# A change to a kernel

A Trainium2 kernel in raw Bass. Each change is traced through the code before it is run; then its result is given, and at the end why.

## The inputs

From the reference program:

~~~python
kernel_name = 'mk_decoder_preln_d1_seqx_r4_0e5453'
~~~

The reference program's inputs, by name, type and shape:

~~~text
x: float32 [8, 512, 256]
ctx_1024: float32 [8, 512, 256]
L0_attn_W_A: float32 [16, 256]
L0_attn_W_V: float32 [256, 256]
L0_attn_W_O: float32 [256, 256]
L0_attn_b_O: float32 [256]
L0_xattn_WK: float32 [256, 256]
L0_xattn_WV: float32 [256, 256]
L0_xattn_WQ: float32 [256, 256]
L0_ffn_router_w: float32 [256, 16]
L0_ffn_wg_r: float32 [16, 256, 64]
L0_ffn_wu_r: float32 [16, 256, 64]
L0_ffn_wd_r: float32 [16, 64, 256]
L0_ffn_wg_s: float32 [2, 256, 128]
L0_ffn_wu_s: float32 [2, 256, 128]
L0_ffn_wd_s: float32 [2, 128, 256]
~~~

## The kernel

This version passes the check below. Parts that the changes do not touch are left out, as marked.

~~~python
from contextlib import ExitStack
import concourse.bass as bass
from concourse import mybir
P = 128
ALU = mybir.AluOpType
ACT = mybir.ActivationFunctionType
AX = mybir.AxisListType
F32 = mybir.dt.float32
F16 = mybir.dt.float16
BF16 = mybir.dt.bfloat16
U32 = mybir.dt.uint32
I32 = mybir.dt.int32
B, S, E = 8, 512, 256
H, D = 16, 16
NE, MR = 16, 64
C = S // P
K2 = E // P
# ... lines 18 to 24 left out
SLOTS = 3
X_H = 256.0
X_W = 64.0
X_Z = 4096.0
X_V = 16.0
X_MIX = 64.0
# ... lines 31 to 34 left out
X_MID = 16.0
TURNED = ["mix.0", "mix.1", "combT", "h2.0", "h2.1", "pt0", "pt1", "pt2", "pt3", "h3.0", "h3.1", "h1.0", "h1.1", "none"]
SCORE = ["z", "g0", "g1", "g2", "s0", "s1", "g3", "s2", "g4", "s3", "g5", "g6", "g7", "g8", "g9", "none"]
# ... lines 38 to 45 stand in the diff
        self.sem, self.per_round, self.before = sem, per_round, before
    def at(self, n, count):
        return n * self.per_round + (count + self.before)
class Banks:
    def __init__(self, order, banks, ready, taken):
# ... lines 51 to 54 left out
        self.ready, self.taken = Signal(ready, n, n), Signal(taken, n, n)
    def bank(self, use):
        return self.banks[self.order.index(use) % 2]
    def is_ready(self, it, use):
        return self.ready.at(it, self.order.index(use) + 1)
    def was_ready(self, it, use):
        return self.ready.at(it, self.order.index(use) + 1 - len(self.order))
    def is_taken(self, it, use):
        return self.taken.at(it, self.order.index(use) + 1)
    def is_free(self, it, use):
        return self.taken.at(it, self.order.index(use) - 1)
    def reach(self, eng, signal, it, use=None):
        key = (id(eng), signal is self.ready)
        at = self.reached.get(key, 0)
        to = len(self.order) if use is None else self.order.index(use)
        if to > at:
            eng.wait_ge(signal.sem, signal.at(it, at))
            eng.sem_inc(signal.sem, to - at)
        self.reached[key] = 0 if use is None else to + 1
    def fill(self, pe, it, use):
        self.reach(pe, self.ready, it, use)
        pe.wait_ge(self.taken.sem, self.is_free(it, use))
    def take(self, dve, it, use):
        self.reach(dve, self.taken, it, use)
    def begin(self, eng, signal, use):
        eng.sem_inc(signal.sem, self.order.index(use))
        self.reached[(id(eng), signal is self.ready)] = self.order.index(use)
def three_passes(pe, out, stationary, moving, start, stop, **kw):
    pe.matmul(out, stationary[0], moving[0], start=start, stop=False, **kw)
    pe.matmul(out, stationary[0], moving[1], start=False, stop=False, **kw)
    return pe.matmul(out, stationary[1], moving[0], start=False, stop=stop, **kw)
def decoder_layer(nc, x, ctxT, wa, wv, wo, bo, wq, wk, wvx, rw, gu_s, wd_s, gu_r, wd_r, out):
    with ExitStack() as ctx:
        def sb(name, shape, dt=F32):
            return ctx.enter_context(nc.sbuf_tensor(name, shape, dt))
        def bank(name, shape=(P, 512), dt=F32):
            return ctx.enter_context(nc.psum_tensor(name, list(shape), dt))
        def sem(name):
            return ctx.enter_context(nc.semaphore(name))
        def sig(name, per_batch, before=0):
# ... lines 95 to 102 left out
        w_r = sb("w_r", [P, 2, K2, NE], F16)
# ... lines 104 to 115 left out
        x_bo = sb("x_bo", [P, C, E])
# ... lines 117 to 127 left out
        cT_in = sb("cT_in", [P, K2, S])
# ... lines 129 to 133 left out
        x_res = sb("x_res", [P, C, E])
# ... lines 135 to 145 left out
        h3T = sb("h3T", [P, 2, K2, S], F16)
        logit = sb("logit", [P, C, NE])
# ... lines 148 to 164 left out
        mid = sb("mid", [P, 2, SLOTS, S], F16)
# ... lines 166 to 184 left out
        pieces = [(n, slice(None), slice(None)) for n in range(names.index("gu_r"))]
        pieces += [(names.index("gu_r"), slice(k, k + 1), slice(at, at + NR // 2))
                   for k in range(K2) for at in range(0, NR, NR // 2)]
        pieces += [(names.index("wd_r"), slice(at, at + PAIRS // 2), slice(None)) for at in range(0, PAIRS, PAIRS // 2)]
        borrowed = {"gu_s": (x_out, 0), "wd_s": (h3, 0), "wo": (h3, 2), "wvx": (x_res, 0)}
        stage = sb("stage", [P, sum(k * n for name, _, _, k, n in loads if name not in borrowed)])
        staged, at = {}, 0
        for name, _, _, k, n in loads:
            if name in borrowed:
                buffer, c = borrowed[name]
                flat = buffer[:, c:c + k * n // E].rearrange("p c e -> p (c e)")
            else:
                flat = stage[:, at:at + k * n]
# ... lines 198 to 212 stand in the diff
        wide = bank("wide", [P, 2, 512])
        comb_dram = nc.dram_tensor("comb_scratch", [NE, S], F32, kind="Internal").ap()
        q_dram = nc.dram_tensor("q_scratch", [B, P, 2 * K2 * S], F16, kind="Internal").ap()
        v_dram = nc.dram_tensor("v_scratch", [B, P, 2 * C * E], F16, kind="Internal").ap()
        z_dram = nc.dram_tensor("z_scratch", [B, 2 * H, ZROW], F16, kind="Internal").ap()
# ... lines 218 to 222 left out
        qk_lo = sem("qk_lo")
        const_made = sem("const_made")
        pads_stored = sem("pads_stored")
# ... lines 226 to 232 stand in the diff
        toep_loaded = sig("toep_loaded", 32)
        y_stored = sig("y_stored", 16, 16)
        stats_done = [sig(f"stats_done{n}", 1) for n in range(3)]
# ... lines 236 to 240 left out
        c_hi = sig("c_hi", K2)
        c_split = sig("c_split", K2)
        ctx_ready = sig("ctx_ready", UNITS)
        ctx_hi = sig("ctx_hi", UNITS)
        ctx_taken = sig("ctx_taken", UNITS)
# ... lines 246 to 277 left out
        def hold(eng, signal, value):
            eng.wait_ge(signal.sem, value)
            eng.sem_inc(held[eng.engine], 1)
        def backwards(row):
            return row.rearrange("p (c t) -> p c t", t=P)[:, :, ::-1]
        def parts(t, *index):
            return [t[(slice(None), a, *index)] for a in range(2)]
        def iterations(eng, iteration, start=1):
            if start <= 0:
# ... lines 287 to 293 stand in the diff
            iteration(B + 1, False, False, True, False)
        def context_unit(n, u, half):
            if u < K2:
                return pairs[n][0][:, half, u], X_Q / X_QK
            return (pairs[n][1][:, half, 2 * (u - K2):2 * (u - K2) + 2].rearrange("p c e -> p (c e)"), X_VX / X_W)
        block = ctx.enter_context(nc.Block())
        @block.sync
        def _(sp):
            def load_x(b):
                sp.wait_ge(h_ready[0].sem, h_ready[0].at(b, 0))
                sp.wait_ge(x_biased.sem, x_biased.at(b, 0))
# ... lines 305 to 318 stand in the diff
            load_x(0)
            for n, (name, src, _, _, _) in enumerate(loads):
                sp.dma_start(staged[name], src.rearrange("(k p) n -> p k n", p=P)).then_inc(w_loaded[n], 16)
                if name == "wk":
                    load_context(0)
                    sp.dma_start(b_o[:], bo.partition_broadcast(P)).then_inc(bo_loaded, 16)
                if name == "wo":
                    sp.wait_ge(const_made, 1)
                    sp.dma_start(z_dram.rearrange("b r s -> (b r) s")[:, 0:PAD].rearrange("(n p) s -> p n s", p=P),
# ... lines 328 to 334 stand in the diff
                                 z_parts[:]).then_inc(z_stored.sem, 16)
                if d:
                    sp.wait_ge(turned.taken.sem, turned.is_taken(it, "combT"))
                    sp.dma_start(comb_dram, combT[:]).then_inc(comb_stored.sem, 16)
                    sp.wait_ge(comb_stored.sem, comb_stored.at(it - 2, 16))
                    for at in range(0, PAIRS, PAIRS // 2):
                        for g in range(2):
                            rows_of = bass.AP(comb_dram.tensor, comb_dram.offset + (2 * at + g) * S,
                                              [[0, MR], [2 * S, PAIRS // 2], [1, S]])
                            sp.dma_start(comb_rows[MR * g:MR * g + MR, at:at + PAIRS // 2], rows_of)\
                                .then_inc(comb_loaded[2 * at // PAIRS].sem, 16)
                if f and m and not d:
                    load_context(5)
                if f:
                    sp.wait_ge(z_stored.sem, z_stored.at(it, 16))
                    if not m:
                        sp.wait_ge(pads_stored, 16)
                    if m:
                        sp.wait_ge(mix_ready.sem, mix_ready.at(it - 1, 2))
                    for a in range(2):
                        src = z_dram[it, a * H:(a + 1) * H, PAD - P + 1:ZROW]
                        skewed = bass.AP(src.tensor, src.offset, [[1, P], [ZROW, H], [1, S]])
                        sp.dma_start(toep[:, a], skewed).then_inc(toep_loaded.sem, 16)
                if f and not m:
                    load_context(2)
                    load_context(3)
                    store_context(1)
                    load_context(4)
                if n and m:
# ... lines 364 to 376 stand in the diff
                    sp.wait_ge(y_taken.sem, y_taken.at(it - 2, 1))
                    sp.dma_start(out[it - 2].rearrange("(c p) e -> p c e", p=P), x_out[:]).then_inc(y_stored.sem, 16)
            iteration(0, True, False, False, True)
            iteration(1, True, True, False, True)
            sp.wait_ge(w_lo, len(pieces))
            iterations(sp, iteration, 2)
            sp.wait_ge(y_stored.sem, y_stored.at(B, 0))
        @block.gpsimd
        def _(pool):
# ... lines 386 to 389 left out
            pool.iota(expert_no_i[:], pattern=[[1, NE]], base=0, channel_multiplier=0).then_inc(const_made, 1)
# ... lines 391 to 401 left out
            def reciprocal_deviation(b, n):
                hold(pool, aggr_done[n], aggr_done[n].at(b, 1))
                pool.tensor_scalar(var_eps[n][:], mean_var[n][:, :, 1], EPS, X_H ** -2, ALU.add,
                                   ALU.mult).then_inc(eps_added[n].sem, 1)
                pool.wait_ge(eps_added[n].sem, eps_added[n].at(b, 1))
                pool.tensor_tensor(rstd[n][:], var_eps[n][:], minus_half[:], ALU.pow).then_inc(rstd_done[n].sem, 1)
            def part_mid(b, j):
                pool.wait_ge(mid_hi.sem, mid_hi.at(b, j + 1))
                pool.tensor_tensor(mid[:, 1, j % SLOTS], gated[:, j % SLOTS], mid[:, 0, j % SLOTS],
                                   ALU.subtract).then_inc(mid_split.sem, 1)
            def add_bias(b):
                pool.wait_ge(bo_loaded, 16)
                for c in range(C):
                    last = pool.tensor_tensor(x_bo[:, c], x_in[:, c], b_o[:], ALU.add)
                last.then_inc(x_biased.sem, 1)
# ... lines 417 to 425 stand in the diff
                if f and not d:
                    part_context_columns(2 * m)
                if f:
                    if m:
                        pool.wait_ge(z_stored.sem, z_stored.at(it, 0))
                    hold(pool, score.taken, score.is_taken(it, "z"))
                    pool.tensor_scalar(z_norm[:], z_exp[:], z_rsum[:], X_Z, ALU.mult, ALU.mult)\
                        .then_inc(z_scaled.sem, 1)
                    hold(pool, z_scaled, z_scaled.at(it, 1))
                    pool.tensor_copy(z_parts[:, 0], z_norm[:]).then_inc(z_scaled.sem, 1)
                    pool.wait_ge(z_scaled.sem, z_scaled.at(it, 2))
                    pool.tensor_tensor(z_parts[:, 1], z_norm[:], z_parts[:, 0], ALU.subtract).then_inc(z_split.sem, 1)
                if d:
# ... lines 439 to 444 stand in the diff
                    part_context_columns(3)
                if m:
                    reciprocal_deviation(it - 1, 1)
                if f and m:
                    pool.wait_ge(rows.taken.sem, rows.is_taken(it, "o2"))
                    add_bias(it)
                for j in range(MID):
                    if d and j:
# ... lines 453 to 463 stand in the diff
        @block.scalar
        def _(act):
            act.sem_inc(mix_taken.sem, 2)
            act.sem_inc(y_stored.sem, 16)
            def part_weights(some):
                for i in some:
# ... lines 470 to 472 left out
                    act.activation(dst[:, 0, k, at], staged[name][:, k, at], ACT.Copy, scale=X_W).then_inc(w_hi, 1)
            def part_product():
                for k in range(K2):
                    act.wait_ge(qk_product, k + 1)
                    act.activation(w_qk[:, 0, k], wide[:, k, 0:E], ACT.Copy,
                                   scale=X_QK / (X_W * X_W * 16)).then_inc(qk_hi, 1)
            def part_turned(it, b, dst, hi, use, scale=1.0, reverse=False):
                for k in range(K2):
                    act.wait_ge(turned.ready.sem, turned.is_ready(it, f"{use}.{k}"))
                    src = turned.bank(f"{use}.{k}")[:]
                    act.activation(dst[:, 0, k], backwards(src) if reverse else src, ACT.Copy,
                                   scale=scale).then_inc(hi.sem, 1)
            def take_mix(b, g):
                act.wait_ge(mix_ready.sem, mix_ready.at(b, g + 1))
                act.activation(mix[:, :, P * g:P * g + P].rearrange("p c (h d) -> p h c d", d=D),
                               wide[:, g].rearrange("p (h c d) -> p h c d", c=C, d=D),
                               ACT.Copy, scale=X_MIX / (X_Z * X_V)).then_inc(mix_taken.sem, 1)
            def part_values(it, b, c):
                act.wait_ge(rows.ready.sem, rows.is_ready(it, f"v{c}"))
# ... lines 492 to 505 stand in the diff
                    act.activation(dst, wide[:, u % 2], ACT.Copy, scale=scale).then_inc(ctx_hi.sem, 1)
            def exp_scores(it, b, c):
                act.wait_ge(score_maxed.sem, score_maxed.at(b, c + 1))
                n = P * (c + 1)
                act.activation(prob[:, c % 2, 0:n], score.bank(f"s{c}")[:, 0:n], ACT.Exp, bias=s_bias[:, c:c + 1],
                               scale=1 / (X_Q * X_H), accum_out=s_sum[:, c:c + 1]).then_inc(prob_ready.sem, 1)
            def part_prob(it, b, c):
                act.wait_ge(turned.ready.sem, turned.is_ready(it, f"pt{c}"))
                n = P * (c + 1)
                act.activation(probT[:, 0, c % 2, 0:n], turned.bank(f"pt{c}")[:, 0:n], ACT.Copy,
                               scale=X_P).then_inc(probT_hi.sem, 1)
            def tanh(it, b, j):
                act.wait_ge(mid_split.sem, mid_split.at(b, j + 1 - SLOTS))
                act.wait_ge(score.ready.sem, score.is_ready(it, f"g{j}"))
                act.activation(gated[:, j % SLOTS], score.bank(f"g{j}")[:], ACT.Tanh,
                               scale=0.5 / (X_H * X_W)).then_inc(tanh_done.sem, 1)
# ... lines 522 to 528 stand in the diff
                    part_weights(range(12, 14))
                    part_context(1, (2, 3))
                    part_weights(range(14, len(pieces)))
                if f:
                    act.wait_ge(z_maxed.sem, z_maxed.at(it, 2))
                    act.activation(z_exp[:], backwards(score.bank("z")[0:H, :]), ACT.Exp, bias=z_bias[:],
                                   scale=D ** -0.5 / (X_H * X_W), accum_out=z_sum[:]).then_inc(z_exped.sem, 1)
                if first:
                    part_context_columns(3)
# ... lines 538 to 547 left out
                if first:
                    act.wait_ge(ctx_stored[1], 32)
# ... lines 550 to 553 left out
                if f and not m:
                    part_context_columns(1)
                    part_weights(range(MIDDLE, 10))
                    part_context(0, (0, 1))
# ... lines 558 to 568 stand in the diff
                    part_context_columns(4)
                if m:
                    part_turned(it, it - 1, h2T, h2T_hi, "h2")
                    exp_scores(it, it - 1, 0)
# ... lines 573 to 580 stand in the diff
                            exp_scores(it, it - 1, j - 1)
# ... lines 582 to 589 stand in the diff
                    part_mid(it - 2, MID - 1)
                if n:
                    part_turned(it, it + 1, h1T, h1T_hi, "h1", reverse=True)
                if f and not m:
                    part_context_columns(2)
# ... lines 595 to 598 left out
            part_context_columns(0)
            iteration(0, True, False, False, True)
            iterations(act, iteration)
        @block.vector
        def _(dve):
            turned.begin(dve, turned.taken, "h1.0")
            for banks in (score, rows):
                dve.sem_inc(banks.taken.sem, len(banks.order))
# ... lines 607 to 609 left out
            def part_weights(some):
                for i in some:
# ... lines 612 to 614 left out
                    dve.scalar_tensor_tensor(dst[:, 1, k, at], staged[name][:, k, at], X_W, dst[:, 0, k, at],
                                             ALU.mult, ALU.subtract).then_inc(w_lo, 1)
            def part_product():
                for k in range(K2):
                    dve.wait_ge(qk_hi, k + 1)
                    dve.scalar_tensor_tensor(w_qk[:, 1, k], wide[:, k, 0:E], X_QK / (X_W * X_W * 16), w_qk[:, 0, k],
                                             ALU.mult, ALU.subtract).then_inc(qk_lo, 1)
            def statistics(n, src, blocks):
                for c in blocks:
                    last = dve.bn_stats(stats[n][:, c], src[:, c])
                return last
# ... lines 626 to 631 left out
            def normalise(b, it, n, src, dst, first=False):
                if not first:
                    dve.wait_ge(turned.ready.sem, turned.was_ready(it, f"h{n + 1}.1"))
# ... lines 635 to 639 left out
            def part_turned(it, b, dst, hi, use, reverse=False):
                for k in range(K2):
# ... lines 642 to 644 left out
                    dve.tensor_tensor(dst[:, 1, k], backwards(src) if reverse else src, dst[:, 0, k],
                                      ALU.subtract).then_inc(turned.taken.sem, 1)
            def part_values(it, b, c):
                rows.take(dve, it, f"v{c}")
                dve.wait_ge(val_hi.sem, val_hi.at(b, c // 2 + 1))
                dve.scalar_tensor_tensor(val[:, 1, c:c + 2].rearrange("p c e -> p (c e)"), rows.bank(f"v{c}")[:],
                                         X_V / (X_H * X_W), val[:, 0, c:c + 2].rearrange("p c e -> p (c e)"),
                                         ALU.mult, ALU.subtract).then_inc(rows.taken.sem, 1)
            def part_context(n, units):
                for u in units:
                    dve.wait_ge(ctx_hi.sem, ctx_hi.at(n, u + 1))
                    hi, scale = context_unit(n, u, 0)
                    lo, _ = context_unit(n, u, 1)
                    dve.scalar_tensor_tensor(lo, wide[:, u % 2], scale, hi, ALU.mult,
                                             ALU.subtract).then_inc(ctx_taken.sem, 1)
            def score_max(it, b, c):
                score.take(dve, it, f"s{c}")
                dve.wait_ge(score.ready.sem, score.is_ready(it, f"s{c}"))
                dve.reduce_max(s_nmax[:, c:c + 1], score.bank(f"s{c}")[:, 0:P * (c + 1)], AX.X,
                               negate=True).then_inc(row_max.sem, 1)
                dve.wait_ge(row_max.sem, row_max.at(b, c + 1))
                dve.tensor_scalar(s_bias[:, c:c + 1], s_nmax[:, c:c + 1], 1 / (X_Q * X_H), None,
                                  ALU.mult).then_inc(score_maxed.sem, 1)
            def score_sum(it, b, c):
                dve.wait_ge(prob_ready.sem, prob_ready.at(b, c + 1))
                dve.tensor_scalar(s_scaled[:, c:c + 1], s_sum[:, c:c + 1], X_P * X_VX, None,
                                  ALU.mult).then_inc(prob_scaled.sem, 1)
                dve.wait_ge(prob_scaled.sem, prob_scaled.at(b, c + 1))
                dve.reciprocal(s_rsum[:, c:c + 1], s_scaled[:, c:c + 1]).then_inc(score.taken.sem, 1)
            def part_prob(it, b, c):
# ... lines 675 to 677 left out
                dve.scalar_tensor_tensor(probT[:, 1, c % 2, 0:n], turned.bank(f"pt{c}")[:, 0:n], X_P,
                                         probT[:, 0, c % 2, 0:n], ALU.mult, ALU.subtract).then_inc(turned.taken.sem, 1)
            def attended(it, c):
                rows.take(dve, it, f"p{c}")
                dve.wait_ge(score.taken.sem, score.is_taken(it, f"s{c}"))
                dve.wait_ge(rows.ready.sem, rows.is_ready(it, f"p{c}"))
                dve.scalar_tensor_tensor(x_res[:, c], rows.bank(f"p{c}")[:, 0:E], s_rsum[:, c:c + 1], x_res[:, c],
                                         ALU.mult, ALU.add).then_inc(rows.taken.sem, 1)
            def gate(it, b, j):
# ... lines 687 to 690 left out
                dve.scalar_tensor_tensor(to, to, 1.0, score.bank(f"g{j}")[:], ALU.add,
                                         ALU.mult).then_inc(score.taken.sem, 1)
                dve.wait_ge(score.taken.sem, score.is_taken(it, f"g{j}"))
                if j >= NSH:
                    loaded = comb_loaded[2 * (j - NSH) // PAIRS]
                    dve.wait_ge(loaded.sem, loaded.at(b, 32))
                    dve.tensor_tensor(to, to, comb_rows[:, j - NSH], ALU.mult).then_inc(opened.sem, 1)
                    dve.wait_ge(opened.sem, opened.at(b, j - NSH + 1))
                dve.wait_ge(rows.ready.sem, rows.is_ready(it, f"u{j}"))
                dve.scalar_tensor_tensor(to, to, X_MID / (2 * (X_H * X_W) ** 2), rows.bank(f"u{j}")[:], ALU.mult,
                                         ALU.mult).then_inc(rows.taken.sem, 1)
                dve.wait_ge(rows.taken.sem, rows.is_taken(it, f"u{j}"))
                dve.sem_inc(gated_done.sem, 1)
            def route(it, b):
                rows.take(dve, it, "logit")
                dve.wait_ge(rows.ready.sem, rows.is_ready(it, "logit"))
                dve.tensor_scalar(logit[:], rows.bank("logit")[:, 0:C * NE].rearrange("p (c e) -> p c e", c=C),
                                  1 / (X_H * X_W), None, ALU.mult).then_inc(rows.taken.sem, 1)
# ... lines 709 to 721 left out
            def weigh(b):
# ... lines 723 to 726 left out
                dve.scalar_tensor_tensor(w_den[:], l_sum[:], 1e-9, w_one[:], ALU.mult, ALU.add).then_inc(weighed.sem, 1)
# ... lines 728 to 730 left out
                dve.tensor_tensor(w_2[:], w_1[:], e2[:], ALU.mult).then_inc(weighed.sem, 1)
                dve.wait_ge(weighed.sem, weighed.at(b, 6))
                for c in range(C):
                    dve.tensor_scalar(comb1[:, c], expert_no[:], top_f[:, c, 0:1], w_1[:, c:c + 1],
                                      ALU.is_equal, ALU.mult)
                    last = dve.tensor_scalar(comb2[:, c], expert_no[:], top_f[:, c, 1:2], w_2[:, c:c + 1],
                                             ALU.is_equal, ALU.mult)
# ... lines 738 to 740 left out
            def take_comb(it):
                turned.take(dve, it, "combT")
                dve.wait_ge(turned.ready.sem, turned.is_ready(it, "combT"))
                dve.tensor_copy(combT[:], turned.bank("combT")[0:NE, :]).then_inc(turned.taken.sem, 1)
# ... lines 745 to 751 stand in the diff
                    part_weights(range(12, 14))
                    part_context(1, (2, 3))
                    part_weights(range(14, len(pieces)))
                if f:
                    score.take(dve, it, "z")
                    dve.wait_ge(score.ready.sem, score.is_ready(it, "z"))
                    dve.reduce_max(z_nmax[:], score.bank("z")[0:H, :], AX.X, negate=True).then_inc(z_maxed.sem, 1)
                    dve.wait_ge(z_maxed.sem, z_maxed.at(it, 1))
                    dve.tensor_scalar(z_bias[:], z_nmax[:], D ** -0.5 / (X_H * X_W), None,
                                      ALU.mult).then_inc(z_maxed.sem, 1)
                if d:
                    route(it, it - 2)
                    if not m:
                        score.take(dve, it, "g0")
                        rows.take(dve, it, "u0")
                if f:
                    dve.wait_ge(z_exped.sem, z_exped.at(it, 1))
                    dve.reciprocal(z_rsum[:], z_sum[:]).then_inc(score.taken.sem, 1)
# ... lines 770 to 777 left out
                if f and not m:
# ... lines 779 to 782 left out
                    part_context(0, (0, 1))
                    part_weights(range(10, 11))
                    part_context(0, (2, 3))
                    part_weights(range(11, 12))
                if d and m:
                    take_comb(it)
                if d:
                    gate(it, it - 2, 0)
# ... lines 791 to 808 stand in the diff
                    part_context(2, (0, 1))
                if m:
                    normalise(it - 1, it, 1, x_res, h2)
                if first:
                    part_context(2, (2, 3))
                if d:
# ... lines 815 to 823 stand in the diff
                    if m:
                        at = j - AHEAD
                        if not d and at < C:
# ... lines 827 to 829 left out
                        if 0 <= at - 2 < C - 1:
                            hold(dve, rows.taken, rows.is_taken(it, f"p{at - 2}"))
                            statistics(2, x_res, [at - 2])
                        if d and at < C:
                            part_prob(it, it - 1, at)
                        if j - 1 < C:
                            score_max(it, it - 1, j - 1)
                            score_sum(it, it - 1, j - 1)
# ... lines 838 to 874 left out
        def _(pe):
            turned.begin(pe, turned.ready, "h1.0")
            for banks in (score, rows):
                pe.sem_inc(banks.ready.sem, len(banks.order))
            pe.wait_ge(const_made, 9)
            def turn(it, use, src):
                for k in range(K2):
# ... lines 882 to 885 left out
                    last.then_inc(turned.ready.sem, 1)
            def project(it, use, src, w):
# ... lines 888 to 893 left out
                last.then_inc(rows.ready.sem, 1)
            def context(n, units):
                if 0 in units:
                    pe.wait_ge(c_split.sem, c_split.at(n, K2))
                for u in units:
                    if ctx_taken.at(n, u - 1) > 0:
                        pe.wait_ge(ctx_taken.sem, ctx_taken.at(n, u - 1))
                    for c in range(2):
                        for k in range(K2):
                            if u < K2:
                                if c:
                                    continue
                                last = three_passes(pe, wide[:, u], parts(w_qk, k, slice(P * u, P * u + P)),
                                                    parts(cTs[n % 2], k, slice(None)), start=(k == 0),
                                                    stop=(k == K2 - 1))
                            else:
                                at = P * (2 * (u - K2) + c)
                                last = three_passes(pe, wide[:, u % 2, E * c:E * c + E],
                                                    parts(cTs[n % 2], k, slice(at, at + P)),
                                                    parts(w_vx, k, slice(None)), start=(k == 0), stop=(k == K2 - 1))
                    last.then_inc(ctx_ready.sem, 1)
            def toeplitz(it, b, g):
                if g == 0:
                    pe.wait_ge(toep_loaded.sem, toep_loaded.at(b, 32))
                    pe.wait_ge(rows.taken.sem, rows.is_taken(it - 1, "v2"))
# ... lines 919 to 927 left out
            def scores(it, c):
# ... lines 929 to 934 left out
                pe.matmul(to[:, n - P:n], ident16[:], future[:], start=False, stop=True,
                          skip_group_check=True).then_inc(score.ready.sem, 1)
            def turn_probs(it, b, c):
# ... lines 938 to 942 left out
                last.then_inc(turned.ready.sem, 1)
            def attend(it, c):
                rows.fill(pe, it, f"p{c}")
                pe.wait_ge(turned.taken.sem, turned.is_taken(it, f"pt{c}"))
# ... lines 947 to 949 left out
                last.then_inc(rows.ready.sem, 1)
            def gate_up(it, j):
                for at, banks, use in ((0, score, f"g{j}"), (P, rows, f"u{j}")):
                    banks.fill(pe, it, use)
                    for k in range(K2):
                        last = three_passes(pe, banks.bank(use)[:],
                                            parts(w_gu, k, slice(2 * P * j + at, 2 * P * j + at + P)),
                                            parts(h3T, k, slice(None)), start=(k == 0), stop=(k == K2 - 1))
                    last.then_inc(banks.ready.sem, 1)
            def turn_comb(it):
                turned.fill(pe, it, "combT")
                pe.wait_ge(weighed.sem, weighed.at(it - 2, 8))
                for c in range(C):
                    last = pe.transpose(turned.bank("combT")[0:NE, P * c:P * c + P], comb[:, c], ident[:])
                last.then_inc(turned.ready.sem, 1)
            def down(b, j):
                pe.wait_ge(mid_split.sem, mid_split.at(b, j + 1))
                for c in range(C):
                    last = three_passes(pe, wide[:, c // 2, E * (c % 2):E * (c % 2) + E],
                                        parts(mid, j % SLOTS, slice(P * c, P * c + P)), parts(w_d, j, slice(None)),
# ... lines 970 to 984 stand in the diff
                    score.fill(pe, it, "z")
                    pe.wait_ge(turned.taken.sem, turned.is_taken(it - 1, "h1.1"))
                    for k in range(K2):
                        last = three_passes(pe, score.bank("z")[0:H, :], parts(w_a, k, slice(None)),
# ... lines 989 to 995 stand in the diff
                    project(it, "v0", h1T, w_v)
                if m:
                    pe.wait_ge(mix_taken.sem, mix_taken.at(it - 1, 2))
# ... lines 999 to 1001 left out
                if f and not m:
                    context(0, range(UNITS))
# ... lines 1004 to 1007 left out
                if m:
                    pe.wait_ge(turned.taken.sem, turned.is_taken(it, "mix.1"))
                    project(it, "o0", mixT, w_o)
# ... lines 1011 to 1019 stand in the diff
                if d and not m:
                    pe.wait_ge(y_taken.sem, y_taken.at(it - 2, 0))
                    down(it - 2, 0)
                if first:
                    context(2, range(UNITS))
# ... lines 1025 to 1029 left out
                if m:
                    pe.wait_ge(ctx_loaded.sem, ctx_loaded.at(it - 1, 0))
                    if first:
                        pe.wait_ge(ctx_taken.sem, ctx_taken.at(0, UNITS))
                    pe.wait_ge(turned.taken.sem, turned.is_taken(it, "h2.1"))
# ... lines 1035 to 1065 left out
                if f and not m:
                    context(1, range(UNITS))
                for banks in (turned, score, rows):
                    banks.reach(pe, banks.ready, it)
            pe.wait_ge(h_ready[0].sem, h_ready[0].at(0, 1))
            turn(-1, "h1", h1)
            turned.reach(pe, turned.ready, -1)
            pe.wait_ge(w_lo, EARLY)
            for n in range(K2):
                for k in range(K2):
                    last = three_passes(pe, wide[:, n, 0:E], parts(w_q, k, slice(P * n, P * n + P)),
                                        parts(w_k, k, slice(None)), start=(k == 0), stop=(k == K2 - 1))
                last.then_inc(qk_product, 1)
            pe.wait_ge(w_lo, MIDDLE)
            pe.wait_ge(qk_lo, 2)
# ... lines 1081 to 1087 stand in the diff
            iteration(B + 1, False, False, True, False)
def kernel(x, ctx_1024, L0_attn_W_A, L0_attn_W_V, L0_attn_W_O, L0_attn_b_O, L0_xattn_WK, L0_xattn_WV,
           L0_xattn_WQ, L0_ffn_router_w, L0_ffn_wg_r, L0_ffn_wu_r, L0_ffn_wd_r, L0_ffn_wg_s, L0_ffn_wu_s,
# ... lines 1091 to 1098 left out
    arrays = {
        "x": np.asarray(x),
        "ctxT": np.ascontiguousarray(np.transpose(np.asarray(ctx_1024), (0, 2, 1))),
# ... lines 1102 to 1121 left out
~~~

## The check

Each version is built for the chip and then run in the instruction-level simulator with its race detector on. The run must end, and the outputs must be finite and agree with the reference within bounds. A version can fail by a data race, a semaphore race, a deadlock, NaN or inf, wrong values, a read of memory that it has not written, or a refusal by the build. The simulator fills memory that was never written with NaN and refuses most reads of bytes that still belong to an earlier tile.

## Change 1, to the kernel above

~~~diff
--- before.py
+++ after.py
@@ -38,8 +38,9 @@
 ROWS = (["logit", "v0", "v2", "u0", "o0", "o2", "u1", "u2", "u3", "u4", "p0", "u5", "p1", "u6", "p2", "u7"]
         + ["p3", "u8", "u9", "none"])
 AHEAD = 3
-CONTEXT_AT = {3: (3, (0, 1)), 4: (3, (2, 3)), 5: (4, (0, 1)), 6: (4, (2, 3)), 7: (5, (0, 1, 2, 3)),
-              8: (6, (0, 1, 2, 3)), 9: (7, (0, 1, 2, 3))}
+CONTEXT_AT = {4: (3, (0, 1)), 5: (3, (2, 3)), 6: (4, (0, 1)), 7: (4, (2, 3)), 8: (5, (0, 1, 2, 3))}
+SAME_PAIR = {5: 2, 6: 4, 7: 6}
+CONTEXT_IN = {2: 6, 3: 7}
 UNITS = 4
 class Signal:
     def __init__(self, sem, per_round, before=0):
@@ -198,15 +199,16 @@
                 at += k * n
             staged[name] = flat.rearrange("p (k n) -> p k n", k=k)
         comb_rows = stage[:, 0:PAIRS * S].rearrange("p (q s) -> p q s", q=PAIRS)
-        cT_ins = [cT_in[:], mid[:].rearrange("p a j s -> p (a j s)").bitcast(F32)[:, 0:K2 * S]
+        cT_ins = 4 * [cT_in[:], mid[:].rearrange("p a j s -> p (a j s)").bitcast(F32)[:, 0:K2 * S]
                   .rearrange("p (k s) -> p k s", k=K2)]
+        cT_ins[7] = cT_in[:]
         cTs = [cT[:], w_q_k[:].rearrange("p w a k e -> p (w a k e)").rearrange("p (a k s) -> p a k s", a=2, k=K2)]
         pairs = [(qT[:], vx[:]), (mixT[:], probT[:].rearrange("p a n (k e) -> p a (n k) e", e=E))]
         for n in range(3):
             q_v = [stage[:, 1024 * (2 * n + i):1024 * (2 * n + i + 1)].bitcast(F16) for i in range(2)]
             pairs.append((q_v[0].rearrange("p (a k s) -> p a k s", a=2, k=K2),
                           q_v[1].rearrange("p (a c e) -> p a c e", a=2, c=C)))
-        pairs += pairs[2:5]
+        pairs += [pairs[2], pairs[4], pairs[4]]
         turned = Banks(TURNED, [bank(f"turned{k}") for k in range(2)], sem("turned_ready"), sem("turned_taken"))
         score = Banks(SCORE, [bank(f"score{k}") for k in range(2)], sem("score_ready"), sem("score_taken"))
         rows = Banks(ROWS, [bank(f"rows{k}") for k in range(2)], sem("rows_ready"), sem("rows_taken"))
@@ -226,7 +228,7 @@
         bo_loaded = sem("bo_loaded")
         held = {eng.engine: sem(f"held_{n}") for n, eng in (("dve", nc.vector), ("pool", nc.gpsimd))}
         x_loaded = sig("x_loaded", 16)
-        c_loaded = [sem(f"c_loaded{n}") for n in range(2)]
+        c_loaded = [sem(f"c_loaded{n}") for n in range(B)]
         ctx_stored = [sem(f"ctx_stored{n}") for n in range(B)]
         ctx_loaded = sig("ctx_loaded", 32)
         z_stored = sig("z_stored", 16)
@@ -287,7 +289,9 @@
                 iteration(0, True, False, False, True)
             if start <= 1:
                 iteration(1, True, True, False, True)
-            with eng.Fori(2, B - 1) as it:
+            for it, c in CONTEXT_IN.items():
+                iteration(it, True, True, True, True, c)
+            with eng.Fori(2 + len(CONTEXT_IN), B - 1) as it:
                 iteration(it, True, True, True, True)
             iteration(B - 1, True, True, True, False)
             iteration(B, False, True, True, False)
@@ -305,14 +309,16 @@
                 sp.dma_start(x_in[:], x[b].rearrange("(c p) e -> p c e", p=P)).then_inc(x_loaded.sem, 16)
             def load_context(n):
                 if n >= 2:
-                    sp.wait_ge(c_split.sem, c_split.at(n - 2, K2))
-                sp.dma_start(cT_ins[n % 2], ctxT[n].rearrange("(k p) s -> p k s", p=P)).then_inc(c_loaded[n % 2], 16)
+                    sp.wait_ge(c_split.sem, c_split.at(n - 2 if n < B - 1 else n - 1, K2))
+                sp.dma_start(cT_ins[n], ctxT[n].rearrange("(k p) s -> p k s", p=P)).then_inc(c_loaded[n], 16)
             def store_context(n):
                 sp.wait_ge(ctx_taken.sem, ctx_taken.at(n, UNITS))
                 for dram, buf, inner in ((q_dram, pairs[n][0], "p a k s -> p (a k s)"),
                                          (v_dram, pairs[n][1], "p a c e -> p (a c e)")):
                     sp.dma_start(dram[n], buf.rearrange(inner)).then_inc(ctx_stored[n], 16)
             def fetch_context(it, b):
+                if isinstance(b, int):
+                    sp.wait_ge(ctx_stored[b], 32)
                 sp.wait_ge(rows.ready.sem, rows.is_ready(it, "p3"))
                 sp.dma_start(qT[:].rearrange("p a k s -> p (a k s)"), q_dram[b]).then_inc(ctx_loaded.sem, 16)
                 sp.dma_start(vx[:].rearrange("p a c e -> p (a c e)"), v_dram[b]).then_inc(ctx_loaded.sem, 16)
@@ -328,7 +334,7 @@
                                  zeros16[:]).then_inc(pads_stored, 16)
             load_context(1)
             load_x(1)
-            def iteration(it, f, m, d, n):
+            def iteration(it, f, m, d, n, c=None):
                 if f:
                     sp.wait_ge(z_split.sem, z_split.at(it, 1))
                     sp.dma_start(z_dram[it, :, PAD:ZROW].rearrange("(a h) s -> h a s", a=2),
@@ -364,13 +370,14 @@
                     load_x(it + 1)
                 if f and m and not d:
                     store_context(2)
+                    store_context(3)
                     load_context(6)
-                    store_context(3)
-                    load_context(7)
-                    for k in range(4, B):
-                        store_context(k)
-                    for k in range(1, B):
-                        sp.wait_ge(ctx_stored[k], 32)
+                    store_context(4)
+                    store_context(5)
+                if c is not None:
+                    store_context(c)
+                    if c + 1 < B:
+                        load_context(c + 1)
                 if f and m:
                     fetch_context(it, it)
                 if d:
@@ -417,9 +424,9 @@
             def part_context_columns(n):
                 for k in range(K2):
                     pool.wait_ge(c_hi.sem, c_hi.at(n, k + 1))
-                    pool.tensor_tensor(cTs[n % 2][:, 1, k], cT_ins[n % 2][:, k], cTs[n % 2][:, 0, k],
+                    pool.tensor_tensor(cTs[n % 2][:, 1, k], cT_ins[n][:, k], cTs[n % 2][:, 0, k],
                                        ALU.subtract).then_inc(c_split.sem, 1)
-            def iteration(it, f, m, d, n):
+            def iteration(it, f, m, d, n, c=None):
                 first = f and m and not d
                 if f and not m:
                     add_bias(it)
@@ -439,6 +446,8 @@
                     pool.wait_ge(h_ready[2].sem, h_ready[2].at(it - 2, 1))
                     hold(pool, y_stored, y_stored.at(it - 2, 0))
                     pool.tensor_copy(x_out[:], x_res[:]).then_inc(x_kept.sem, 1)
+                if c is not None:
+                    part_context_columns(c)
                 if d:
                     part_mid(it - 2, 0)
                 if first:
@@ -453,11 +462,11 @@
                         part_mid(it - 2, j)
                     if f and not m and j == 2:
                         part_context_columns(1)
-                    if first and j in (0, 2, 7, 9):
-                        part_context_columns({0: 4, 2: 5, 7: 6, 9: 7}[j])
+                    if first and j in (0, 2):
+                        part_context_columns(4 + j // 2)
                     if n and j == (4 if d else 5 if m else 1):
                         reciprocal_deviation(it + 1, 0)
-                    if m and j == (8 if first else 5):
+                    if m and j == (8 if first else 6):
                         reciprocal_deviation(it - 1, 2)
             reciprocal_deviation(0, 0)
             iterations(pool, iteration, 0)
@@ -492,14 +501,14 @@
                 act.activation(val[:, 0, c:c + 2].rearrange("p c e -> p (c e)"), rows.bank(f"v{c}")[:], ACT.Copy,
                                scale=X_V / (X_H * X_W)).then_inc(val_hi.sem, 1)
             def part_context_columns(n):
-                act.wait_ge(c_loaded[n % 2], 16 * (n // 2 + 1))
+                act.wait_ge(c_loaded[n], 16)
                 if n >= 2:
                     act.wait_ge(ctx_ready.sem, ctx_ready.at(n - 2, UNITS))
                 for k in range(K2):
-                    act.activation(cTs[n % 2][:, 0, k], cT_ins[n % 2][:, k], ACT.Copy).then_inc(c_hi.sem, 1)
+                    act.activation(cTs[n % 2][:, 0, k], cT_ins[n][:, k], ACT.Copy).then_inc(c_hi.sem, 1)
             def part_context(n, units):
-                if n >= 5 and 0 in units:
-                    act.wait_ge(ctx_stored[n - 3], 32)
+                if n in SAME_PAIR and 0 in units:
+                    act.wait_ge(ctx_stored[SAME_PAIR[n]], 32)
                 for u in units:
                     act.wait_ge(ctx_ready.sem, ctx_ready.at(n, u + 1))
                     dst, scale = context_unit(n, u, 0)
@@ -522,7 +531,7 @@
             def part_mid(b, j):
                 act.wait_ge(gated_done.sem, gated_done.at(b, j + 1))
                 act.activation(mid[:, 0, j % SLOTS], gated[:, j % SLOTS], ACT.Copy).then_inc(mid_hi.sem, 1)
-            def iteration(it, f, m, d, n):
+            def iteration(it, f, m, d, n, c=None):
                 first = f and m and not d
                 if first:
                     part_context(1, (0, 1))
@@ -558,11 +567,15 @@
                     part_weights(range(10, 11))
                     part_context(0, (2, 3))
                     part_weights(range(11, 12))
+                if c is not None:
+                    part_context_columns(c)
                 for j in range(AHEAD):
+                    if c is not None and j == 1:
+                        part_context(c, range(UNITS))
                     if d:
-                        tanh(it, it - 2, j)
                         if j:
                             part_mid(it - 2, j - 1)
+                        tanh(it, it - 2, j)
                 if first:
                     act.wait_ge(w_lo, len(pieces))
                     part_context(2, range(UNITS))
@@ -573,8 +586,8 @@
                     exp_scores(it, it - 1, 1)
                 for j in range(AHEAD, MID):
                     if d:
+                        part_mid(it - 2, j - 1)
                         tanh(it, it - 2, j)
-                        part_mid(it - 2, j - 1)
                     if m and j < C + AHEAD:
                         part_prob(it, it - 1, j - AHEAD)
                         if j - 1 < C:
@@ -582,8 +595,8 @@
                     if first and j in CONTEXT_AT:
                         k, units = CONTEXT_AT[j]
                         part_context(k, units)
-                        if units[-1] == UNITS - 1 and k + 2 < B:
-                            part_context_columns(k + 2)
+                        if (k, units[-1]) == (3, UNITS - 1):
+                            part_context_columns(5)
                 if m:
                     part_turned(it, it - 1, h3T, h3T_hi, "h3")
                 if d:
@@ -745,7 +758,7 @@
             def x_statistics(b):
                 dve.wait_ge(x_loaded.sem, x_loaded.at(b, 16))
                 aggregate(b, 0, statistics(0, x_in, range(C)))
-            def iteration(it, f, m, d, n):
+            def iteration(it, f, m, d, n, c=None):
                 first = f and m and not d
                 if first:
                     part_context(1, (0, 1))
@@ -791,18 +804,20 @@
                 if m:
                     dve.wait_ge(x_biased.sem, x_biased.at(it - 1, 1))
                     dve.wait_ge(x_kept.sem, x_kept.at(it - 2, 1))
-                    for c in range(0, C, 2):
-                        rows.take(dve, it, f"o{c}")
-                        dve.wait_ge(rows.ready.sem, rows.is_ready(it, f"o{c}"))
-                        dve.scalar_tensor_tensor(x_res[:, c:c + 2],
-                                                 rows.bank(f"o{c}")[:].rearrange("p (c e) -> p c e", c=2),
-                                                 1 / (X_MIX * X_W), x_bo[:, c:c + 2], ALU.mult,
+                    for k in range(0, C, 2):
+                        rows.take(dve, it, f"o{k}")
+                        dve.wait_ge(rows.ready.sem, rows.is_ready(it, f"o{k}"))
+                        dve.scalar_tensor_tensor(x_res[:, k:k + 2],
+                                                 rows.bank(f"o{k}")[:].rearrange("p (c e) -> p c e", c=2),
+                                                 1 / (X_MIX * X_W), x_bo[:, k:k + 2], ALU.mult,
                                                  ALU.add).then_inc(rows.taken.sem, 1)
-                        hold(dve, rows.taken, rows.is_taken(it, f"o{c}"))
-                        last = statistics(1, x_res, range(c, c + 2))
+                        hold(dve, rows.taken, rows.is_taken(it, f"o{k}"))
+                        last = statistics(1, x_res, range(k, k + 2))
                     aggregate(it - 1, 1, last)
                 if d and not m:
                     take_comb(it)
+                if c is not None:
+                    part_context(c, range(UNITS))
                 if d:
                     gate(it, it - 2, 1)
                 if first:
@@ -815,9 +830,10 @@
                     gate(it, it - 2, 2)
                 if m:
                     part_turned(it, it - 1, h2T, h2T_hi, "h2")
-                    for c in range(2):
-                        score_max(it, it - 1, c)
-                        score_sum(it, it - 1, c)
+                    for k in range(2):
+                        score_max(it, it - 1, k)
+                    for k in range(2):
+                        score_sum(it, it - 1, k)
                 for j in range(AHEAD, MID):
                     if d:
                         gate(it, it - 2, j)
@@ -970,15 +986,15 @@
                                         start=(j == 0 and c % 2 == 0), stop=(j == MID - 1), skip_group_check=True)
                 if j == MID - 1:
                     last.then_inc(y_ready.sem, 1)
-            def iteration(it, f, m, d, n):
+            def iteration(it, f, m, d, n, c=None):
                 first = f and m and not d
                 if d:
                     rows.fill(pe, it, "logit")
                     pe.wait_ge(turned.taken.sem, turned.is_taken(it - 1, "h3.1"))
-                    for c in range(C):
+                    for q in range(C):
                         for k in range(K2):
-                            last = three_passes(pe, rows.bank("logit")[:, NE * c:NE * c + NE],
-                                                parts(h3T, k, slice(P * c, P * c + P)), parts(w_r, k, slice(None)),
+                            last = three_passes(pe, rows.bank("logit")[:, NE * q:NE * q + NE],
+                                                parts(h3T, k, slice(P * q, P * q + P)), parts(w_r, k, slice(None)),
                                                 start=(k == 0), stop=(k == K2 - 1))
                     last.then_inc(rows.ready.sem, 1)
                 if f:
@@ -989,7 +1005,7 @@
                                             parts(h1T, k, slice(None)), start=(k == 0), stop=(k == K2 - 1))
                     last.then_inc(score.ready.sem, 1)
                 if m:
-                    pe.wait_ge(ctx_taken.sem, ctx_taken.at(1 if first else B - 1, UNITS))
+                    pe.wait_ge(ctx_taken.sem, ctx_taken.at(1 if first else 5 if c == 6 else 6 if c == 7 else B - 1, UNITS))
                     toeplitz(it, it - 1, 0)
                     toeplitz(it, it - 1, 1)
                 if f:
@@ -1011,9 +1027,13 @@
                     project(it, "o2", mixT, w_o)
                 if d and not m:
                     turn_comb(it)
+                if c is not None:
+                    context(c, range(UNITS))
                 if d:
                     gate_up(it, 1)
                 if d and m:
+                    if c is not None:
+                        pe.wait_ge(ctx_taken.sem, ctx_taken.at(c, UNITS))
                     down(it - 2, 0)
                 if d:
                     gate_up(it, 2)
@@ -1081,7 +1101,9 @@
             iteration(0, True, False, False, True)
             iteration(1, True, True, False, True)
             pe.wait_ge(w_lo, len(pieces))
-            with pe.Fori(2, B - 1) as it:
+            for it, c in CONTEXT_IN.items():
+                iteration(it, True, True, True, True, c)
+            with pe.Fori(2 + len(CONTEXT_IN), B - 1) as it:
                 iteration(it, True, True, True, True)
             iteration(B - 1, True, True, True, False)
             iteration(B, False, True, True, False)
~~~

### Trace

1. Hunks, in order.
- `CONTEXT_AT` loses contexts 6 and 7. `SAME_PAIR` and `CONTEXT_IN = {2: 6, 3: 7}` are new.
- `cT_ins` becomes eight entries, with index 7 set to `cT_in`. `pairs` 5, 6, 7 become `pairs[2]`, `pairs[4]`, `pairs[4]`.
- `c_loaded` becomes one semaphore per context.
- Iterations 2 and 3 are unrolled with `c`; `Fori` starts at 4 (also on PE).
- SP: new waits in `load_context` and `fetch_context`; iteration 1 stores 2, 3, 4, 5 and drops the loop that waits for every `ctx_stored`; iterations 2 and 3 store `c`.
- Pool, ACT, DVE and PE each gain context work for `c`. On ACT `part_mid` moves ahead of `tanh`; on Pool one reciprocal moves from j 5 to 6; on DVE two `score_max` precede two `score_sum`; loop names are renamed.

2. Does the input staging stay safe? Contexts 0, 2, 4, 6 and 7 use `cT_in`; 1, 3 and 5 use the bytes of `mid`. Load 6 waits `c_split.at(4, 2)` = 10. Load 7 waits `c_split.at(6, 2)` = 14, which is Pool's last read of context 6, itself behind ACT's `c_hi`. Context 5 leaves `mid` before `c_split` of 5; ACT then waits `ctx_ready` of 5 before its first `part_mid` in iteration 2. Each `c_loaded[n]` receives one 16 and is waited at 16. This closes.

3. Are the split columns `cTs[n % 2]` free? ACT waits `ctx_ready.at(n - 2, UNITS)`: for 6 the matmuls of 4, for 7 those of 5. Pool's half follows `c_hi`. Closed by that line.

4. Does `wide` collide? In iteration 2 PE waits `ctx_taken.at(5, 4)` = 24 before `toeplitz`, and the printed `mix_taken.at(it - 1, 2)` wait stands before the o projections. Context 6 unit 0 waits 23, unit 1 waits 24, unit 2 waits 25, unit 3 waits 26. `down(it - 2, 0)` then waits `ctx_taken.at(6, 4)` = 28. Iteration 3 starts `toeplitz` at 28 and waits 32 before `down`; the loop waits 32. The body of `toeplitz` is partly left out. The printed waits cover the new uses.

5. Can the new order deadlock? In iteration 2 ACT runs columns 6, `tanh` 0, context 6, `part_mid` 0, `tanh` 1. DVE runs gate 0, x_res, context 6, gate 1. PE runs context 6 before `gate_up(it, 1)`. Pool splits columns 6 before `part_mid` 0. SP issued load 6 in iteration 1. At each later j, `part_mid(j - 1)` needs gate j-1, which needs only `tanh` j-1, already issued. No cycle appears.

6. Does the `score_max` reorder disturb `score.taken`? s0 and s1 are adjacent in `SCORE`, so the second `take` finds `to == at` and adds nothing. The reciprocals still increment s0, then s1, on one engine. Harmless.

7. Which bytes do the pairs hold? `comb_rows = stage[:, 0:PAIRS * S]`. The constant is left out, but `comb_dram` has 16 rows, addressed as `2 * at + g`, so PAIRS is 8 and `comb_rows` covers floats 0 to 4095. Pair 2 is floats 0–2047, pair 3 is 2048–4095, pair 4 is 4096–6143. Contexts 2 and 5 therefore lie in the first half of `comb_rows`, 3 in the second, and 4, 6, 7 outside it. Moving 6 and 7 to pair 4 keeps them clear of `comb_rows`.

8. What orders the stores of 2, 3 and 5 before `comb_rows` is first loaded? SP iteration 1 issues stores 2, 3, 4 and 5, each behind only `ctx_taken.at(n, UNITS)`. The removed line was `sp.wait_ge(ctx_stored[k], 32)` for k 1 to 7. After `fetch_context(1, 1)` and the `w_lo` wait, SP goes on to iteration 2: `z_split`, a z store, then under `d` the combT wait, the `comb_dram` store, a wait on `comb_stored`, and the `comb_rows` DMAs into `stage`.

9. Surviving `ctx_stored` waits: ACT waits `ctx_stored[2]` before context 5. This reaches SP through `ctx_taken` of 5, so store 2 is ordered. ACT waits 4 before context 6 and 6 before context 7. SP waits 1, 2, 3 and 7 in `fetch_context`, because `isinstance(b, int)` is false in the loop (4 to 6). The wait for 3 comes in iteration 3, after iteration 2 has already loaded `comb_rows`. No printed wait names 5 at all.

10. Can another signal stand in for stores 3 and 5? `comb_stored` belongs to a later DMA from the same engine. The Trainium skill's DMA page says that completion is not FIFO per issuing engine: a later DMA may reach its full count while earlier ones are unfinished, and only a full count, not a partial one, says that a DMA's data has landed. Within one ring an earlier descriptor has finished reading once a later one completes, but a wait on the later DMA does not carry that across 16 engines unless both use the same rings. Thus the load of floats 0–2047 against the read of store 5, and that of 2048–4095 against store 3, lack a semaphore edge.

11. Is the DRAM read of context 5 ordered? At `it` = 5 in the loop `q_dram[b]` and `v_dram[b]` are fetched with no `ctx_stored` wait. Store 4 is covered through ACT, `ctx_taken` of 6 and SP's store 6; store 6 likewise through context 7. Nothing does this for store 5. This is a read after write, for which the same page requires the first DMA's own semaphore. The kernel elsewhere honours it: z and comb stores are waited explicitly on SP before being read back. Some ACT and DVE lines are left out, and no statement is made about them; the printed SP path holds no such wait.

12. Weighing: values would probably be right in time, since stores 3 and 5 have long to land, so a wrong number is less likely than a report of unordered accesses. The first met is `comb_rows` in iteration 2 over stores 3 and 5, then the fetch of context 5. The remaining doubt is whether the detector treats DMAs of one issuing queue as ordered. The forecast is a data race.

Verdict before the run: it fails with a data race (chance of passing: 21 in 100).

### Result

The version passed the check.

## Why change 1 passed

A near version deadlocked:

~~~text
DeadlockException: Deadlock detected!
simulate(): machine quiescent with 16 timeline(s) still parked — deadlock:
  core 0 I-134: parked on SemWait { wait: SyncWait { sync_type: semaphore, id: 163, ant_name: Some("x_biased"), wait_mode: sem_ge_imm, wait_value: Some(4), wait_reg: None }, receive_overhead_ns: 0 }
  core 0 I-1955: parked on SemWait { wait: SyncWait { sync_type: semaphore, id: 167, ant_name: Some("ctx_hi"), wait_mode: sem_ge_imm, wait_value: Some(25), wait_reg: None }, receive_overhead_ns: 7 }
[cut]
~~~

From that version to this one:

~~~diff
--- before.py
+++ after.py
@@ -447,4 +447,6 @@
                     hold(pool, y_stored, y_stored.at(it - 2, 0))
                     pool.tensor_copy(x_out[:], x_res[:]).then_inc(x_kept.sem, 1)
+                if c is not None:
+                    part_context_columns(c)
                 if d:
                     part_mid(it - 2, 0)
@@ -463,6 +465,4 @@
                     if first and j in (0, 2):
                         part_context_columns(4 + j // 2)
-                    if c is not None and j == 0:
-                        part_context_columns(c)
                     if n and j == (4 if d else 5 if m else 1):
                         reciprocal_deviation(it + 1, 0)
~~~

The easiest place to break is Pool's order in iterations 2 and 3. There `part_context_columns(c)` stands before `part_mid(it - 2, 0)`.

ACT issues `part_context(c, range(UNITS))` at `j == 1`, ahead of its `part_mid(it - 2, 0)`. That context work needs PE's `context(c, range(UNITS))`, which waits `c_split.at(n, K2)`: 14 for context 6. Pool's column split supplies those increments.

In the near version the split came in the `j == 0` trip, after Pool's `part_mid(it - 2, 0)`, which waits `mid_hi`. ACT produces that `mid_hi` only after context 6. The cycle is Pool, ACT, PE, Pool, on every schedule.

The message fits: `ctx_hi` at 25 is `ctx_hi.at(6, 1)`, DVE's first unit of context 6. The `x_biased` wait is likely a bystander, since Pool never reaches its next `add_bias`; that semaphore's declaration is left out, so its value 4 is not tied to a line.

The code decides the order, and the message confirms the stall. With the moved lines Pool needs only ACT's `c_hi`, which ACT issues before its context work.

The trace in hindsight. Step 10 went wrong, and steps 11 and 12 followed it. It named the exception, "unless both use the same rings", and never counted the rings.

The Trainium skill's DMA page says each engine's semaphore increment lands only after every earlier write from that engine. The context stores are 128 partitions wide, so k is 16. The later comb store has 16 rows, so k is likely 16 too. Its full count, `sp.wait_ge(comb_stored.sem, comb_stored.at(it - 2, 16))`, then covers stores 3 and 5 before `comb_rows` is loaded.

Likewise ACT's `act.wait_ge(ctx_stored[SAME_PAIR[n]], 32)` for context 7 waits for store 6, issued after store 5. It reaches SP through `ctx_taken` of 7 and `store_context(c)`, before the loop fetches context 5.

How the detector orders these DMAs is not shown; a chip run is not run. Step 5 closed the deadlock risk correctly, though `gate` needs more than `tanh`. Step 7 is loose in one point: the old `pairs += pairs[2:5]` already put context 7 in pair 4, so only context 6 moved there.

To carry over. When a change drops a DMA's own semaphore wait, count k for it and for the later waited DMA from the same issuing engine before calling a race. When work moves between engines, check each engine's order against the waits in both directions.
